# A change to a kernel

A Trainium2 kernel in raw Bass. Each change is traced through the code before it is run; then its result is given, and at the end why.

## The inputs

From the reference program:

~~~python
kernel_name = 'mk_sandwich_d2_jaxref_r8_2b9d07'
~~~

The reference program's inputs, by name, type and shape:

~~~text
L0_attn_x: float32 [2, 2048, 128]
L0_attn_W_qkv: float32 [384, 128]
L0_attn_b_qkv: float32 [384]
L0_ffn_router_w: float32 [8, 128]
L0_ffn_w_fc: float32 [8, 512, 128]
L0_ffn_w_proj: float32 [8, 128, 512]
L0_ffn_shared_fc: float32 [512, 128]
L0_ffn_shared_proj: float32 [128, 512]
L1_attn_W_q: float32 [128, 128]
L1_attn_b_q: float32 [128]
L1_attn_W_k: float32 [128, 128]
L1_attn_b_k: float32 [128]
L1_attn_W_v: float32 [128, 128]
L1_attn_b_v: float32 [128]
L1_attn_W_a: float32 [128, 128]
L1_attn_b_a: float32 [128]
L1_ffn_wqkv: float32 [2, 128, 1536]
L1_ffn_q_scale: float32 [2, 64]
L1_ffn_k_scale: float32 [2, 64]
L1_ffn_wo: float32 [2, 512, 128]
L1_ffn_ln_g: float32 [2, 128]
L1_ffn_ln_b: float32 [2, 128]
L1_ffn_w1: float32 [2, 128, 682]
L1_ffn_b1: float32 [2, 682]
L1_ffn_w2: float32 [2, 341, 128]
L1_ffn_b2: float32 [2, 128]
~~~

## The kernel

This version passes the check below. Parts that the changes do not touch are left out, as marked.

~~~python
from contextlib import ExitStack
import numpy as np
import concourse.bass as bass
from concourse import mybir
ALU = mybir.AluOpType
ACT = mybir.ActivationFunctionType
F32 = mybir.dt.float32
BF16 = mybir.dt.bfloat16
F32R = mybir.dt.float32r
AX = mybir.AxisListType.X
P = 128
B, N = 2, 2048
G = 512
NIT = N // G
NC = G // P
E, FF = 8, 512
NF = FF // P
NE = E + 1
H, DH, W = 8, 64, 64
INNER = H * DH
NM = INNER // P
DEPTH = 2
HID = 341
HC = [P, P, HID - 2 * P]
# ... lines 25 to 31 stand in the diff
    c["ident"] = np.eye(P, dtype=np.float32)
    c["mean_w"] = np.full((P, P), 1.0 / P, np.float32)
    c["center_w"] = (np.eye(P) - 1.0 / P).astype(np.float32)
    d = i[None, :] - i[:, None]
    c["decay"] = (np.where(d >= 0, ALPHA ** np.maximum(d, 0), 0.0) / np.sqrt(P)).astype(np.float32)
    c["qdecay"] = np.broadcast_to(ALPHA ** (i + 1.0) / np.sqrt(P), (P, P)).astype(np.float32)
# ... lines 38 to 44 stand in the diff
    before = np.where(k >= q, 0.0, NEG)
    rest = np.concatenate([np.concatenate([own, before], 1), np.concatenate([before, own], 1)], 0)
    first = rest.copy()
    first[:W, W:] = NEG
    c["band"] = np.stack([np.tile(first, (1, 4)), np.tile(rest, (1, 4))], 1).astype(np.float32)
    half = np.arange(0, DH, 2, dtype=np.float32)
    inv = (1.0 / np.float32(10000.0) ** (half / np.float32(DH))).astype(np.float32)
    t = np.arange(N, dtype=np.float32)
    fr = (t[:, None] * inv[None, :]).astype(np.float32)
    base = ((half + np.float32(0.4 * DH)) / np.float32(1.4 * DH)).astype(np.float32)
    power = ((t - N // 2) / np.float32(W // 2)).astype(np.float32)
# ... lines 56 to 60 left out
    c["rot"] = np.stack([lay(cos * sc, False), lay(sin * sc, True), lay(cos / sc, False), lay(sin / sc, True)], 1).astype(np.float32)
    return c
def sandwich_kernel(nc, a, out):
    with ExitStack() as ctx:
        def sb(name, shape, dt=F32):
            return ctx.enter_context(nc.sbuf_tensor(name, shape, dt))
        def sem(name):
            return ctx.enter_context(nc.semaphore(name))
        def sems(phase, names, streams=B):
            return {n: [nc.alloc_semaphore(f"{phase}_{n}_{b}") for b in range(streams)] for n in names.split()}
# ... lines 71 to 73 left out
        NS, PASSES = 2 * B, NIT // 2
        bank = [[ctx.enter_context(nc.psum_tensor(f"bank{b}{i}", [P, G], F32)) for i in range(4)] for b in range(B)]
        two = [(bank[t % B][t // B * 2], bank[t % B][t // B * 2 + 1]) for t in range(NS)]
# ... lines 77 to 82 left out
        cen = {w: sb(f"{w}_cen", [P, B, G]) for w in ("pre", "post")}
        sq = {w: sb(f"{w}_sq", [P, B, G]) for w in ("pre", "post")}
        xn = {w: sb(f"{w}_xn", [P, B, G]) for w in ("pre", "post")}
        sq4 = [sq[w][:, b, :] for w in sq for b in range(B)]
# ... lines 87 to 90 left out
        def group(it, t):
            return t % B, bass.ds((2 * it + t // B) * G, G)
        KEPT, INPUT = INNER + 2 * HID + 3 * P, 2 * 8 * P + INNER
        wl = sb("wl", [P, DEPTH, KEPT])
        wi_hi, wi_lo = (sb(name, [P, INPUT], F32R) for name in ("wi_hi", "wi_lo"))
        def scope():
            stack = ctx.enter_context(ExitStack())
            return stack, lambda name, shape, dt=F32: stack.enter_context(nc.sbuf_tensor(name, shape, dt))
# ... lines 99 to 105 left out
        def ln_names(pre):
            return " ".join(f"{pre}_{s}" for s in LN.split())
        def ln_pe_center(pe, S, pre, t, n, src, psum):
            pe.wait_ge(S[f"{pre}_in"][t], n)
            nc.tensor.matmul(psum[:, :], center_w[:, :], src, start=True, stop=True).then_inc(S[f"{pre}_cen"][t], 1)
        def ln_act_square(act, S, pre, t, n, psum, to):
            act.wait_ge(S[f"{pre}_cen"][t], n)
            nc.scalar.activation(to, psum[:, :], ACT.Square).then_inc(S[f"{pre}_sq"][t], 1)
        def ln_pe_var(pe, S, pre, t, n, psum, squares):
            pe.wait_ge(S[f"{pre}_sq"][t], n)
            nc.tensor.matmul(psum[:, :], mean_w[:, :], squares, start=True, stop=True).then_inc(S[f"{pre}_var"][t], 1)
        def ln_act_rstd(act, S, pre, t, n, psum, to):
            act.wait_ge(S[f"{pre}_var"][t], n)
            nc.scalar.activation(to, psum[:, :], ACT.Ln, bias=eps[:, :]).then_inc(S[f"{pre}_rstd"][t], 1)
            act.wait_ge(S[f"{pre}_rstd"][t], 2 * n - 1)
            nc.scalar.activation(to, to, ACT.Exp, scale=-0.5).then_inc(S[f"{pre}_rstd"][t], 1)
        def ln_dve_scale(dve, S, pre, t, n, dst, psum, rstd):
            dve.wait_ge(S[f"{pre}_rstd"][t], 2 * n)
# ... lines 124 to 130 stand in the diff
        s_moe = sem("s_moe")
        s_set = sem("s_set")
        s_layers = sem("s_layers")
        s_input = sem("s_input")
        s_rot = sem("s_rot")
        s_band = sem("s_band")
        vec = sb("vec", [P, DEPTH, 13])
        pair_ones = sb("pair_ones", [P, P])
        eps6 = sb("eps6", [P, 1])
        ten_ln2 = sb("ten_ln2", [P, 1])
        zero = sb("zero", [P, 1])
        causal = sb("causal", [P, P])
        w_g = sb("w_g", [P, 4 * P])
        b_g = sb("b_g", [P, 3])
        nb_gate = sb("nb_gate", [P, 1])
        b_v = sb("b_v", [P, P])
        experts_scope, sbe = scope()
        wfc = sbe("wfc", [P, NE * FF])
# ... lines 149 to 157 left out
        with nc.Block() as block:
            @block.sync
            def _(sp):
                def load_x(half):
                    for b in range(B):
                        cols = slice(half * N // 2, (half + 1) * N // 2)
                        sp.dma_start(x[:, b, cols], a["xT"][:, b * N:(b + 1) * N][:, cols]).then_inc(s_x, 16)
                load_x(0)
                for t, name in loads0:
                    sp.dma_start(t[:, :], a[name]).then_inc(s_loaded, 16)
                sp.dma_start(w_a[:, :], a["wqkvT"]).then_inc(s_loaded, 16)
# ... lines 169 to 184 left out
            def _(dve):
                nc.vector.memset(eps[:, :], 1e-5).then_inc(s_set, 1)
                nc.vector.memset(eps6[:, :], 1e-6).then_inc(s_set, 1)
                nc.vector.memset(zero[:, :], 0.0).then_inc(s_set, 1)
                nc.vector.memset(ten_ln2[:, :], float(10 * np.log(2.0))).then_inc(s_set, 1)
                dve.wait_ge(s_loaded, 16 * (len(loads0) + 3))
                nc.vector.tensor_copy(ident_bf[:, :], ident[:, :]).then_inc(s_set, 1)
        S = sems("lin", ln_names("pre") + " qkT qk qg kv kvb kw scores dstate probs o " + ln_names("post") + " done", NS)
# ... lines 193 to 196 left out
        kv = [kvs[:, t, :, :] for t in range(NS)]
# ... lines 198 to 201 left out
        with nc.Block() as block:
            @block.tensor
            def _(pe):
                with pe.Fori(0, PASSES) as it:
                    n = it + 1
                    for t in range(NS):
                        b, cols = group(it, t)
# ... lines 209 to 214 left out
                        nc.tensor.matmul(two[t][1][:, :], w_a[:, P:2 * P], xn4[t], start=True, stop=True).then_inc(S["qk"][t], 1)
# ... lines 216 to 248 left out
            def _(dve):
# ... lines 250 to 281 left out
            def _(act):
                nc.scalar.preload_act_table_set(LN_EXP)
                with act.Fori(0, PASSES) as it:
# ... lines 285 to 289 left out
                    for t in range(NS):
                        act.wait_ge(S["qk"][t], n)
                        nc.scalar.activation(qT[t], two[t][0][:, :], ACT.Identity, bias=b_qk[:, 0:1]).then_inc(S["qkT"][t], 1)
                        nc.scalar.activation(kT[t], two[t][1][:, :], ACT.Identity, bias=b_qk[:, 1:2]).then_inc(S["qkT"][t], 1)
                    for t in range(NS):
                        act.wait_ge(S["kvb"][t], 2 * n)
                        nc.scalar.activation(chunks(kw[t]), kv[t][:, :, 0:P], ACT.Copy, scale=kdecay[:, 0:1]).then_inc(S["kw"][t], 1)
# ... lines 297 to 299 left out
                    for t in range(NS):
                        ln_act_square(act, S, "post", t, n, two[t][0], sq4[t])
                    for t in range(NS):
                        ln_act_rstd(act, S, "post", t, n, two[t][1], sq4[t])
            @block.gpsimd
            def _(pool):
                for t in range(NS):
                    nc.gpsimd.sem_inc(S["pre_in"][t], 1)
                pool.wait_ge(s_x, 2 * 16 * B)
                for t in range(NS):
                    nc.gpsimd.sem_inc(S["pre_in"][t], PASSES - 1)
                with pool.Fori(0, PASSES) as it:
                    n = it + 1
                    for t in range(NS):
                        pool.wait_ge(S["qkT"][t], 2 * n)
                        nc.gpsimd.tensor_tensor(chunks(qg[t]), chunks(qT[t]), over_chunks(qdecay), ALU.mult).then_inc(S["qg"][t], 1)
                    for t in range(NS):
                        b, cols = group(it, t)
                        pool.wait_ge(S["post_out"][t], n)
# ... lines 319 to 333 stand in the diff
        HALVES = range(0, NF // 2), range(NF // 2, NF)
        PRE_CENTER, PRE_VAR = 4, 6
        def started(q):
            return not isinstance(q, int) or q > 0
        with nc.Block() as block:
            @block.tensor
            def _(pe):
                def hidden(b, q, k, chunks=range(NF)):
                    e = ORDER[k]
                    for j in chunks:
                        if started(q) or j >= 2:
                            pe.wait_ge(S["relu"][b], q * NF + j - 1)
                        product(bank[b][j % 2][:, :], w_hi[:, e * FF + j * P:e * FF + (j + 1) * P],
                                w_lo[:, e * FF + j * P:e * FF + (j + 1) * P], in_hi[:, b, :], in_lo[:, b, :]
                                ).then_inc(S["fc"][b], 1)
                def project(b, q, k, part=range(NC)):
                    if part[0] == 0:
                        if started(q):
                            pe.wait_ge(S["acc"][b], q)
                        pe.wait_ge(S["hid"][b], q * NF + NF)
# ... lines 354 to 357 left out
                    if part[-1] == NC - 1:
                        mm.then_inc(S["proj"][b], 1)
                def pre_center(b, g, first=False):
                    if not first:
                        pe.wait_ge(S["sub"][b], g)
                    nc.tensor.matmul(bank[b][3][:, :], center_w[:, :], x[:, b, tok(g)], start=True, stop=True
                                     ).then_inc(S["pre_cen"][b], 1)
# ... lines 365 to 369 left out
                def logits(b, n):
                    pe.wait_ge(S["done"][b], n)
                    for c in range(NC):
                        mm = nc.tensor.matmul(bank[b][3][:, c * E:(c + 1) * E], xn["pre"][:, b, c * P:(c + 1) * P],
                                              router[:, :], start=True, stop=True)
# ... lines 375 to 409 left out
                for b in range(B):
                    pe.wait_ge(S["in_lo"][b], 1)
                    pe.wait_ge(S["w_lo"][0], 1)
                    hidden(b, 0, 0)
                project(0, 0, 0)
                pe.wait_ge(S["w_lo"][0], NE)
                with pe.Fori(0, NIT - 1) as it:
                    n = it + 1
                    experts(it, True)
                    for b in range(B):
                        turn(b, it, it + 2)
                        if b == 0:
                            pe.wait_ge(S["in_lo"][0], n + 1)
# ... lines 423 to 425 left out
                    pe.wait_ge(S["in_lo"][1], n + 1)
# ... lines 427 to 430 left out
                experts(NIT - 1, False)
                for b in range(B):
                    turn(b, NIT - 1, NIT)
                for b in range(B):
                    post_center(b, NIT)
                for b in range(B):
# ... lines 437 to 473 stand in the diff
                def square(b, q, chunks=range(NF)):
                    for j in chunks:
                        dve.wait_ge(S["relu"][b], q * NF + j + 1)
                        if started(q) and j == 0:
                            dve.wait_ge(S["proj"][b], q)
                        nc.vector.tensor_tensor(hid[:, b, j, :], relu[:, b, j, :], relu[:, b, j, :], ALU.mult
                                                ).then_inc(S["hid"][b], 1)
# ... lines 481 to 483 left out
                def scale(w, b, n):
                    dve.wait_ge(S[f"{w}_rstd"][b], 2 * n)
                    nc.vector.tensor_tensor(xn[w][:, b, :], cen[w][:, b, :], sq[w][:, b, :], ALU.mult
                                            ).then_inc(S[f"{w}_out"][b], 1)
                def rest(b, n):
                    dve.wait_ge(S["in_hi"][b], n)
                    nc.vector.tensor_tensor(in_lo[:, b, :], xn["pre"][:, b, :], in_hi[:, b, :].bitcast(F32), ALU.subtract
                                            ).then_inc(S["in_lo"][b], 1)
                def start_sum(b, q, g):
                    dve.wait_ge(S["proj"][b], q + 1)
                    if started(q):
                        dve.wait_ge(S["accT"][b], g)
                        dve.wait_ge(S["acc"][b], q)
                    nc.vector.tensor_copy(acc[:, b, :, :], bank[b][2][:, :].rearrange("p (c d) -> p c d", c=NC)
                                          ).then_inc(S["acc"][b], 1)
                def combine(b, g, k):
                    q = g * NE + k
# ... lines 501 to 513 stand in the diff
                    for k in range(1, NE):
                        q = g * NE + k
                        square(0, q)
                        combine(1, g, k - 1)
                        square(1, q)
                        for b in range(B):
                            if more and k == PRE_CENTER + 1:
                                keep("pre", b, g + 2)
                            if more and k == NE - 1:
                                dve.wait_ge(S["fc"][b], (g + 1) * NE * NF)
# ... lines 524 to 538 left out
                with dve.Fori(0, NIT - 1) as it:
# ... lines 540 to 546 left out
                    for b in range(B):
                        dve.wait_ge(S["done"][b], n)
# ... lines 549 to 552 left out
                for b in range(B):
                    dve.wait_ge(S["done"][b], NIT)
                    scale("post", b, NIT)
            @block.scalar
            def _(act):
                nc.scalar.preload_act_table_set(LN_EXP)
                def rectify(b, q, chunks=range(NF)):
                    for j in chunks:
                        act.wait_ge(S["fc"][b], q * NF + j + 1)
                        if started(q):
                            act.wait_ge(S["hid"][b], q * NF + j - NF + 1)
                        nc.scalar.activation(relu[:, b, j, :], bank[b][j % 2][:, :], ACT.Relu).then_inc(S["relu"][b], 1)
                def centred_square(w, b, n):
                    act.wait_ge(S[f"{w}_cen"][b], n)
                    if w == "pre" and started(n - 1):
                        act.wait_ge(S["pre_out"][b], n - 1)
                    nc.scalar.activation(sq[w][:, b, :], bank[b][3][:, :], ACT.Square).then_inc(S[f"{w}_sq"][b], 1)
                def experts(g, more):
# ... lines 571 to 580 stand in the diff
                            if more and k == PRE_VAR + 1:
                                ln_act_rstd(act, S, "pre", b, g + 2, bank[b][3], sq["pre"][:, b, :])
                            if more and k == NE - 1:
                                high(b, g + 2)
                def high(b, n):
                    act.wait_ge(S["pre_out"][b], n)
                    nc.scalar.activation(in_hi[:, b, :], xn["pre"][:, b, :], ACT.Copy).then_inc(S["in_hi"][b], 1)
# ... lines 588 to 596 stand in the diff
                act.wait_ge(s_moe, 32)
                high_weights(0)
                for b in range(B):
                    centred_square("pre", b, 1)
                for b in range(B):
                    ln_act_rstd(act, S, "pre", b, 1, bank[b][3], sq["pre"][:, b, :])
                for b in range(B):
# ... lines 604 to 608 left out
                with act.Fori(0, NIT - 1) as it:
# ... lines 610 to 620 left out
                for b in range(B):
                    take(b, NIT)
                for b in range(B):
                    centred_square("post", b, NIT)
                for b in range(B):
                    ln_act_rstd(act, S, "post", b, NIT, bank[b][3], sq["post"][:, b, :])
            @block.gpsimd
            def _(pool):
                for b in range(B):
                    nc.gpsimd.sem_inc(S["done"][b], 1)
                for k in range(NE):
                    e = slice(ORDER[k] * FF, (ORDER[k] + 1) * FF)
                    pool.wait_ge(S["w_hi"][0], k + 1)
                    nc.gpsimd.tensor_tensor(w_lo[:, e], wfc[:, e], w_hi[:, e].bitcast(F32), ALU.subtract).then_inc(S["w_lo"][0], 1)
                with pool.Fori(0, NIT) as it:
                    for b in range(B):
                        pool.wait_ge(S["post_out"][b], it + 1)
# ... lines 638 to 644 stand in the diff
            @block.tensor
            def _(pe):
                with pe.Fori(0, PASSES) as it:
                    n = it + 1
                    for t in range(NS):
                        b, cols = group(it, t)
                        ln_pe_center(pe, S, "pre", t, n, x[:, b, cols], two[t][0])
                    for t in range(NS):
                        ln_pe_var(pe, S, "pre", t, n, two[t][1], sq4[t])
                    for t in range(NS):
                        pe.wait_ge(S["pre_out"][t], n)
# ... lines 656 to 659 left out
                        mm.then_inc(S["kv"][t], 1)
                    for t in range(NS):
                        pe.wait_ge(S["expd"][t], n)
                        nc.tensor.matmul(two[t][0][:, :], w_g[:, 0:P], xn4[t], start=True, stop=True)
                        pe.wait_ge(S["v"][t], n)
                        nc.tensor.matmul(two[t][1][:, :], w_g[:, P:2 * P], xn4[t], start=True, stop=True).then_inc(S["qk"][t], 1)
                    for t in range(NS):
                        pe.wait_ge(S["qv"][t], 2 * n)
            @block.vector
            def _(dve):
                with dve.Fori(0, PASSES) as it:
                    n = it + 1
                    for t in range(NS):
                        ln_dve_scale(dve, S, "pre", t, n, xn4[t], two[t][0], sq4[t])
                    for t in range(NS):
                        b, cols = group(it, t)
                        dve.wait_ge(S["kv"][t], n)
                        dve.wait_ge(S["expd"][t], n)
                        nc.vector.tensor_tensor(chunks(vs[:, b, cols]), chunks(two[t][1][:, :]), over_chunks(b_v), ALU.add
                                                ).then_inc(S["v"][t], 1)
                    for t in range(NS):
                        b, cols = group(it, t)
                        nc.vector.tensor_scalar(cen4[t], cen4[t], 1.0, None, ALU.add).then_inc(S["plus"][t], 1)
                        dve.wait_ge(S["plus"][t], n)
                        nc.vector.reciprocal(la[:, b, cols], cen4[t]).then_inc(S["A"][t], 1)
            @block.scalar
            def _(act):
                nc.scalar.preload_act_table_set(LN_EXP)
                with act.Fori(0, PASSES) as it:
                    n = it + 1
                    for t in range(NS):
                        ln_act_square(act, S, "pre", t, n, two[t][0], sq4[t])
                    for t in range(NS):
                        ln_act_rstd(act, S, "pre", t, n, two[t][1], sq4[t])
                    for t in range(NS):
                        act.wait_ge(S["kv"][t], n)
                        nc.scalar.activation(cen4[t], two[t][0][:, :], ACT.Exp, bias=nb_gate[:, 0:1], scale=-1.0).then_inc(S["expd"][t], 1)
                    for t in range(NS):
                        b, cols = group(it, t)
                        act.wait_ge(S["qk"][t], n)
                        nc.scalar.activation(qs_[:, b, cols], two[t][0][:, :], ACT.Relu, bias=b_g[:, 0:1]).then_inc(S["qv"][t], 1)
                        nc.scalar.activation(ks_[:, b, cols], two[t][1][:, :], ACT.Relu, bias=b_g[:, 1:2]).then_inc(S["qv"][t], 1)
                    for t in range(NS):
                        b, cols = group(it, t)
                        act.wait_ge(S["A"][t], n)
                        nc.scalar.activation(la[:, b, cols], la[:, b, cols], ACT.Ln, bias=eps6[:, :]).then_inc(S["la"][t], 1)
            @block.gpsimd
            def _(pool):
                for t in range(NS):
                    nc.gpsimd.sem_inc(S["pre_in"][t], PASSES)
        release(S)
        S = sems("gla", "eL wk v wkt wktok scores dstate probs nd plus rec init " + ln_names("post") + " done", NS)
# ... lines 712 to 717 left out
        with nc.Block() as block:
            @block.tensor
            def _(pe):
                pe.wait_ge(S["init"][1], 1)
                with pe.Fori(0, PASSES) as it:
                    n = it + 1
                    for t in range(NS):
                        b, first = t % B, (2 * it + t // B) * G
# ... lines 726 to 744 left out
                    for t in range(NS):
                        b, first = t % B, (2 * it + t // B) * G
# ... lines 747 to 762 left out
            def _(dve):
# ... lines 764 to 767 left out
                with dve.Fori(0, PASSES) as it:
                    n = it + 1
                    for t in range(NS):
                        b, cols = group(it, t)
# ... lines 772 to 796 left out
            def _(act):
                nc.scalar.preload_act_table_set(LN_EXP)
                for b in range(B):
                    act.wait_ge(S["sum"][b], 1)
                with act.Fori(0, PASSES) as it:
                    n = it + 1
                    for t in range(NS):
                        b, cols = group(it, t)
                        nc.scalar.activation(cen4[t], la[:, b, cols], ACT.Exp).then_inc(S["eL"][t], 1)
                    for t in range(NS):
                        act.wait_ge(S["wkt"][t], n)
                        nc.scalar.activation(wkt[t], two[t][0][:, :], ACT.Copy).then_inc(S["wktok"][t], 1)
                    for t in range(NS):
                        act.wait_ge(S["nd"][t], n)
                        act.wait_ge(S["done"][t], n)
                        nc.scalar.activation(xn4[t], two[t][1][:, :], ACT.Identity, bias=eps6[:, :]).then_inc(S["plus"][t], 1)
                    for t in range(NS):
                        ln_act_square(act, S, "post", t, n, two[t][0], sq4[t])
                    for t in range(NS):
                        ln_act_rstd(act, S, "post", t, n, two[t][1], sq4[t])
            @block.gpsimd
            def _(pool):
                for b in range(B):
                    nc.gpsimd.memset(st3[:, b, NSLOT - 1, :], 0.0).then_inc(S["init"][0], 1)
                nc.gpsimd.memset(ones[:, :], 1.0).then_inc(S["init"][1], 1)
                for t in range(NS):
                    nc.gpsimd.sem_inc(S["done"][t], 1)
                with pool.Fori(0, PASSES) as it:
                    for t in range(NS):
                        b, cols = group(it, t)
                        nc.gpsimd.tensor_copy(v3[t], vs[:, b, cols]).then_inc(S["v"][t], 1)
                    for t in range(NS):
                        b, cols = group(it, t)
                        pool.wait_ge(S["post_out"][t], it + 1)
                        nc.gpsimd.tensor_tensor(x[:, b, cols], x[:, b, cols], xn4[t], ALU.add).then_inc(S["done"][t], 1)
        release(S)
        gated_scope.close()
        LO, HI = slice(0, DH), slice(DH, P)
        y = [sb(f"stream{i}", [P, B, N + 1]) for i in range(2)]
        qr = sb("qr", [P, B, NM, G])
        kr = sb("kr", [P, B, NM, W + G])
        vt = sb("vt", [P, B, NC, INNER])
        vb = sb("vb", [P, B, NC + 1, INNER])
        y1 = sb("y1", [P, B, G + 1])
        rot = sb("rot", [P, 4, G])
        band = sb("band_bf", [P, NIT, G], BF16)
        prob = [cen["pre"], sq["pre"]]
# ... lines 844 to 846 left out
        u = [xn["pre"], xn["post"]]
        VALUE = [0, 3, 0]
        hn = cen["pre"]
        small = sb("small", [P, B, 4, H])
        queries = qr[:, :, :, :].rearrange("p b m g -> p (b m g)")
        raw, band_f32 = queries[:, 0:INPUT], queries[:, INPUT:INPUT + 2 * G]
# ... lines 853 to 911 stand in the diff
                at[0] += width
                return wl[:, l, at[0] - width:at[0]]
            w_o = part(INNER).rearrange("p (m w) -> p m w", m=NM)
            w_1 = part(2 * HID)
            w_2 = part(3 * P).rearrange("p (m w) -> p m w", m=3)
            PIECE = 4 * P
            PIECES = [0, 4, 1, 2, 3]
            def w_in(first, width):
                return wi_hi[:, first:first + width], wi_lo[:, first:first + width]
            VALUES_AT = {1: (0,), 3: (1,), 6: (2,), 7: (3,)}
            w_v = w_in(2 * 8 * P, INNER)
            S = sems(f"layer{l}", "w_hi w_lo nokeys go hs_hi hs_lo xy sqr nrm r rotd t3 qk halo v vcp sc0 sc1 mx0 mx1 ex0 ex1 rec0 rec1 pn0 pn1 pt0 pt1 ptc0 ptc1 pv oc wo y1 fold hn ag gl u w2 y2 "
                     + ln_names("mid"))
# ... lines 925 to 928 left out
            with nc.Block() as block:
                @block.sync
                def _(sp):
                    with sp.Fori(0, NIT) as it:
                        n = it + 1
                        for b in range(B):
                            sp.wait_ge(S["vcp"][b], NC * it + 1)
                            sp.dma_start(vb[HI, b, 0, :], vb[HI, b, NC, :]).then_inc(s_last[b], 16)
                        for h in range(2):
                            first, end = h * NC // 2, (h + 1) * NC // 2
                            for b in range(B):
                                sp.wait_ge(S["vcp"][b], NC * it + end)
                                sp.dma_start(vb[LO, b, first:end, :], vt[LO, b, first:end, :]).then_inc(s_vb[b][h], 16)
                                if h == 1:
                                    sp.wait_ge(s_last[b], 16 * n)
                                sp.dma_start(vb[HI, b, first + 1:end + 1, :], vt[HI, b, first:end, :]).then_inc(s_vb[b][h], 16)
                        for b in range(B):
                            sp.wait_ge(S["rotd"][b], 16 * n)
                        sp.dma_start(rot[:, :, :], a["rot"][:, :, bass.ds((n % NIT) * G, G)]).then_inc(s_rot, 16)
# ... lines 948 to 955 left out
                def _(pe):
                    def scores(b, p, c, band_of_chunk):
                        to = bank[b][p]
                        rows = slice(p * DH, (p + 1) * DH)
# ... lines 960 to 975 left out
                    def values(it, b, p, c):
                        pe.wait_ge(S[f"ptc{p}"][b], it * NC + c + 1)
                        rows = slice(p * DH, (p + 1) * DH)
# ... lines 979 to 1017 left out
                                nc.tensor.matmul(bank[b][2][:, :], pair_ones[:, :], sq["pre"][:, b, :], start=True, stop=True
                                                 ).then_inc(S["nrm"][b], 1)
# ... lines 1020 to 1076 left out
                def _(dve):
# ... lines 1078 to 1099 left out
                    with dve.Fori(0, NIT) as it:
# ... lines 1101 to 1108 left out
                                nc.vector.scalar_tensor_tensor(xn["pre"][:, b, :], bank[b][1][:, :], vec[:, l, s0 + 1:s0 + 2],
                                                               rot[:, t0 + 1, :], ALU.mult, ALU.mult).then_inc(S["rotd"][b], 1)
                                dve.wait_ge(S["sqr"][b], it * 8 + m + 1)
                                nc.vector.scalar_tensor_tensor(cen["pre"][:, b, :], bank[b][0][:, :], vec[:, l, s0:s0 + 1],
                                                               rot[:, t0, :], ALU.mult, ALU.mult).then_inc(S["rotd"][b], 1)
# ... lines 1114 to 1153 left out
                            nc.vector.scalar_tensor_tensor(hn[:, b, :], bank[b][0][:, :], vec[:, l, 4:5], sq["pre"][:, b, :],
                                                           ALU.mult, ALU.mult).then_inc(S["hn"][b], 1)
                        for j in range(3):
                            for b in range(B):
                                rows = slice(0, HC[j])
# ... lines 1159 to 1172 left out
                def _(act):
# ... lines 1174 to 1182 left out
                    with act.Fori(0, NIT) as it:
# ... lines 1184 to 1225 left out
                        for j in range(3):
                            for b in range(B):
                                rows = slice(0, HC[j])
# ... lines 1229 to 1235 left out
                def _(pool):
                    for b in range(B):
                        pool.wait_ge(S["nokeys"][b], 1)
                    with pool.Fori(0, NIT) as it:
                        n = it + 1
                        for b in range(B):
                            pool.wait_ge(S["xy"][b], it * 8 + 1)
                            nc.gpsimd.sem_inc(S["go"][b], 1)
                            nc.gpsimd.tensor_copy(kr[:, b, :, 0:W], kr[:, b, :, G:W + G]).then_inc(S["halo"][b], 1)
                        for m in range(8):
                            for b in range(B):
                                pool.wait_ge(S["rotd"][b], (it * 8 + m + 1) * 2)
                                nc.gpsimd.tensor_tensor(cen["pre"][:, b, :], cen["pre"][:, b, :], xn["pre"][:, b, :], ALU.add
                                                        ).then_inc(S["t3"][b], 1)
            release(S)
        S = sems("end", ln_names("post") + " half done", NS)
        yf = y[DEPTH % 2]
        s_out = sem("s_out")
        with nc.Block() as block:
            @block.sync
            def _(sp):
                for i in range(PASSES):
                    for t in range(NS):
                        first = (2 * i + t // B) * G
                        sp.wait_ge(S["done"][t], i + 2)
                        sp.dma_start(out[:, t % B * N + first:t % B * N + first + G], x[:, t % B, first:first + G]).then_inc(s_out, 16)
                sp.wait_ge(s_out, 16 * NS * PASSES)
            @block.tensor
            def _(pe):
                with pe.Fori(0, PASSES) as it:
                    n = it + 1
                    for t in range(NS):
                        ln_pe_center(pe, S, "post", t, n, cen4[t], two[t][0])
                    for t in range(NS):
                        ln_pe_var(pe, S, "post", t, n, two[t][1], sq4[t])
            @block.vector
            def _(dve):
                with dve.Fori(0, PASSES) as it:
                    n = it + 1
                    for t in range(NS):
                        ln_dve_scale(dve, S, "post", t, n, xn4[t], two[t][0], sq4[t])
            @block.scalar
            def _(act):
                with act.Fori(0, PASSES) as it:
                    n = it + 1
                    for t in range(NS):
                        b, first = t % B, (2 * it + t // B) * G
                        act.wait_ge(S["done"][t], n)
                        nc.scalar.activation(cen4[t][LO, :], yf[LO, b, bass.ds(first, G)], ACT.Copy).then_inc(S["half"][t], 1)
                        nc.scalar.activation(cen4[t][HI, :], yf[HI, b, bass.ds(first + 1, G)], ACT.Copy).then_inc(S["post_in"][t], 1)
                    for t in range(NS):
                        ln_act_square(act, S, "post", t, n, two[t][0], sq4[t])
                    for t in range(NS):
                        ln_act_rstd(act, S, "post", t, n, two[t][1], sq4[t])
            @block.gpsimd
            def _(pool):
                for t in range(NS):
                    nc.gpsimd.sem_inc(S["done"][t], 1)
                with pool.Fori(0, PASSES) as it:
                    for t in range(NS):
                        b, cols = group(it, t)
                        pool.wait_ge(S["post_out"][t], it + 1)
                        nc.gpsimd.tensor_tensor(x[:, b, cols], x[:, b, cols], xn4[t], ALU.add).then_inc(S["done"][t], 1)
def kernel(**inputs):
# ... lines 1300 to 1311 left out
    wl, wi = [], []
# ... lines 1313 to 1336 left out
    fc = np.concatenate([f["L0_ffn_w_fc"], f["L0_ffn_shared_fc"][None]], 0)
# ... lines 1338 to 1347 left out
~~~

## The check

Each version is built for the chip and then run in the instruction-level simulator with its race detector on. The run must end, and the outputs must be finite and agree with the reference within bounds. A version can fail by a data race, a semaphore race, a deadlock, NaN or inf, wrong values, a read of memory that it has not written, or a refusal by the build. The simulator fills memory that was never written with NaN and refuses most reads of bytes that still belong to an earlier tile. The race detector takes semaphore waits and drains, with what follows from them, as order. Queue order serves between TensorE's matmuls and transposes, except in the row-tile case below; on another engine it does not order a compute instruction's write after an earlier compute instruction's read, whatever the distance. It also counts as data races, when nothing orders them, two engines on one PSUM bank and 32-partition quadrant, reads included; two matmuls from different row tiles of one tiling mode into one bank and quadrant; and two Pool instructions in which different Q7 cores both read or both write the same 16 partitions, the cores being counted from each operand's start partition. A wait on an engine's compute instruction covers its earlier compute instructions. Most reads of SBUF or PSUM bytes last written under another tensor's name are refused, padding included.

## Change 1, to the kernel above

~~~diff
--- before.py
+++ after.py
@@ -25,7 +25,6 @@
 ALPHA = 0.99
 NEG = -1.0e30
 LN_EXP = "natural_log_exp_and_others"
-STAGES = 4
 def constants():
     i = np.arange(P)
     c = {}
@@ -38,7 +37,7 @@
     c["kdecay"] = (ALPHA ** (P - 1.0 - i)).astype(np.float32)[:, None]
     c["causal"] = (d >= 0).astype(np.float32)
     c["pair_ones"] = np.kron(np.eye(2), np.ones((DH, DH))).astype(np.float32)
-    c["rank"] = np.broadcast_to(E - np.arange(E, dtype=np.float32), (P, NC, E)).copy()
+    c["rank"] = np.broadcast_to(E - np.arange(E, dtype=np.float32), (P, B * NC, E)).copy()
     q = np.arange(W)[:, None]
     k = np.arange(W)[None, :]
     own = np.where(k <= q, 0.0, NEG)
@@ -124,7 +123,7 @@
             nc.vector.tensor_tensor(dst, psum[:, :], rstd, ALU.mult).then_inc(S[f"{pre}_out"][t], 1)
         b_qk = sb("b_qk", [P, 2])
         router = sb("router", [P, E])
-        rank = sb("rank", [P, NC, E])
+        rank = sb("rank", [P, B * NC, E])
         s_loaded = sem("s_loaded")
         s_later = sem("s_later")
         s_x = sem("s_x")
@@ -319,15 +318,15 @@
                         nc.gpsimd.tensor_tensor(x[:, b, cols], x[:, b, cols], xn4[t], ALU.add).then_inc(S["done"][t], 1)
         release(S)
         linear_scope.close()
-        S = sems("moe", "w_hi w_lo in_hi in_lo pre_cen pre_kept pre_sq pre_var pre_rstd pre_out logits sub expd comb route fc relu hid proj acc accT "
+        S = sems("moe", "w_hi w_lo in_hi in_lo pre_cen pre_kept pre_sq pre_var pre_rstd pre_out logits sub expd route fc relu hid proj acc accT "
                  "post_in post_cen post_kept post_sq post_var post_rstd post_out done")
-        ROUTE = 21
+        ROUTE = 22
         br = sbe("br", [P, B, G])
         relu = sbe("relu", [P, B, NF, G])
         hid = sbe("hid", [P, B, NF, G])
         acc = sbe("acc", [P, B, NC, P])
-        rt = sbe("rt", [P, B, 8, NC, E])
-        rs = sbe("rs", [P, B, 8, NC])
+        rt = sbe("rt", [P, 8, B * NC, E])
+        rs = sbe("rs", [P, 8, B * NC])
         w_hi, w_lo = (sbe(n, [P, NE * FF], F32R) for n in ("w_hi", "w_lo"))
         in_hi, in_lo = (sbe(n, [P, B, G], F32R) for n in ("in_hi", "in_lo"))
         ORDER = [E] + list(range(E))
@@ -437,37 +436,40 @@
                     var("post", b, NIT)
             @block.vector
             def _(dve):
-                def route(b, it):
+                def route(it):
                     done = [0]
                     def step(ins):
                         done[0] += 1
-                        ins.then_inc(S["route"][b], 1)
-                        dve.wait_ge(S["route"][b], it * ROUTE + done[0])
+                        ins.then_inc(S["route"][0], 1)
+                        dve.wait_ge(S["route"][0], it * ROUTE + done[0])
                     def spread(k):
-                        return rs[:, b, k, :][:, :, None].to_broadcast([P, NC, E])
+                        return rs[:, k, :][:, :, None].to_broadcast([P, B * NC, E])
                     def pick(prob, m, eq, t, k, hot):
-                        step(nc.vector.tensor_reduce(rs[:, b, m, :], rt[:, b, prob], AX, ALU.max))
-                        step(nc.vector.tensor_tensor(rt[:, b, eq], rt[:, b, prob], spread(m), ALU.is_equal))
-                        step(nc.vector.tensor_tensor(rt[:, b, t], rt[:, b, eq], rank[:, :, :], ALU.mult))
-                        step(nc.vector.tensor_reduce(rs[:, b, k, :], rt[:, b, t], AX, ALU.max))
-                        step(nc.vector.tensor_tensor(rt[:, b, hot], rt[:, b, t], spread(k), ALU.is_equal))
-                    logits = bank[b][3][:, 0:NC * E].rearrange("p (c e) -> p c e", c=NC)
-                    dve.wait_ge(S["logits"][b], it + 1)
-                    step(nc.vector.tensor_reduce(rs[:, b, 0, :], logits, AX, ALU.max))
-                    nc.vector.tensor_tensor(rt[:, b, 0], logits, spread(0), ALU.subtract).then_inc(S["sub"][b], 1)
-                    dve.wait_ge(S["expd"][b], it + 1)
-                    step(nc.vector.tensor_reduce(rs[:, b, 1, :], rt[:, b, 1], AX, ALU.add))
-                    step(nc.vector.reciprocal(rs[:, b, 2, :], rs[:, b, 1, :]))
-                    step(nc.vector.tensor_tensor(rt[:, b, 2], rt[:, b, 1], spread(2), ALU.mult))
+                        step(nc.vector.tensor_reduce(rs[:, m, :], rt[:, prob], AX, ALU.max))
+                        step(nc.vector.tensor_tensor(rt[:, eq], rt[:, prob], spread(m), ALU.is_equal))
+                        step(nc.vector.tensor_tensor(rt[:, t], rt[:, eq], rank[:, :, :], ALU.mult))
+                        step(nc.vector.tensor_reduce(rs[:, k, :], rt[:, t], AX, ALU.max))
+                        step(nc.vector.tensor_tensor(rt[:, hot], rt[:, t], spread(k), ALU.is_equal))
+                    for b in range(B):
+                        rows = slice(b * NC, (b + 1) * NC)
+                        logits = bank[b][3][:, 0:NC * E].rearrange("p (c e) -> p c e", c=NC)
+                        dve.wait_ge(S["logits"][b], it + 1)
+                        step(nc.vector.tensor_reduce(rs[:, 0, rows], logits, AX, ALU.max))
+                        nc.vector.tensor_tensor(rt[:, 0, rows], logits, rs[:, 0, rows][:, :, None].to_broadcast([P, NC, E]),
+                                                ALU.subtract).then_inc(S["sub"][b], 1)
+                    dve.wait_ge(S["expd"][0], it + 1)
+                    step(nc.vector.tensor_reduce(rs[:, 1, :], rt[:, 1], AX, ALU.add))
+                    step(nc.vector.reciprocal(rs[:, 2, :], rs[:, 1, :]))
+                    step(nc.vector.tensor_tensor(rt[:, 2], rt[:, 1], spread(2), ALU.mult))
                     pick(2, 3, 3, 3, 4, 4)
-                    step(nc.vector.scalar_tensor_tensor(rt[:, b, 5], rt[:, b, 4], -2.0, rt[:, b, 2], ALU.mult, ALU.add))
+                    step(nc.vector.scalar_tensor_tensor(rt[:, 5], rt[:, 4], -2.0, rt[:, 2], ALU.mult, ALU.add))
                     pick(5, 5, 6, 6, 6, 7)
-                    step(nc.vector.tensor_tensor(rs[:, b, 7, :], rs[:, b, 3, :], rs[:, b, 5, :], ALU.add))
-                    step(nc.vector.tensor_scalar(rs[:, b, 6, :], rs[:, b, 7, :], 1e-9, None, ALU.max))
-                    step(nc.vector.reciprocal(rs[:, b, 7, :], rs[:, b, 6, :]))
-                    step(nc.vector.tensor_tensor(rt[:, b, 3], rt[:, b, 4], rt[:, b, 7], ALU.add))
-                    step(nc.vector.tensor_tensor(rt[:, b, 5], rt[:, b, 3], rt[:, b, 2], ALU.mult))
-                    step(nc.vector.tensor_tensor(rt[:, b, 6], rt[:, b, 5], spread(7), ALU.mult))
+                    step(nc.vector.tensor_tensor(rs[:, 7, :], rs[:, 3, :], rs[:, 5, :], ALU.add))
+                    step(nc.vector.tensor_scalar(rs[:, 6, :], rs[:, 7, :], 1e-9, None, ALU.max))
+                    step(nc.vector.reciprocal(rs[:, 7, :], rs[:, 6, :]))
+                    step(nc.vector.tensor_tensor(rt[:, 3], rt[:, 4], rt[:, 7], ALU.add))
+                    step(nc.vector.tensor_tensor(rt[:, 5], rt[:, 3], rt[:, 2], ALU.mult))
+                    step(nc.vector.tensor_tensor(rt[:, 6], rt[:, 5], spread(7), ALU.mult))
                     assert done[0] == ROUTE, done[0]
                 dve.wait_ge(s_later, 16 * (len(loads1) + 2))
                 nc.vector.tensor_scalar(nb_gate[:, :], b_g[:, 2:3], -1.0, None, ALU.mult).then_inc(s_set, 1)
@@ -501,13 +503,13 @@
                     if k == 0:
                         start_sum(b, q, g)
                         return
-                    if k == 1:
-                        route(b, g)
+                    if k == 1 and b == 0:
+                        route(g)
                     dve.wait_ge(S["proj"][b], q + 1)
                     dve.wait_ge(S["acc"][b], q)
                     for c in range(NC):
                         ins = nc.vector.scalar_tensor_tensor(acc[:, b, c, :], bank[b][2][:, c * P:(c + 1) * P],
-                                                             rt[:, b, 6, c, ORDER[k]:ORDER[k] + 1], acc[:, b, c, :],
+                                                             rt[:, 6, b * NC + c, ORDER[k]:ORDER[k] + 1], acc[:, b, c, :],
                                                              ALU.mult, ALU.add)
                     ins.then_inc(S["acc"][b], 1)
                 def experts(g, more):
@@ -571,10 +573,8 @@
                     for k in range(1, NE):
                         for b in range(B):
                             rectify(b, g * NE + k)
-                            if k == 1 and b == 1:
-                                probabilities(0, g)
-                            if k == 2 and b == 0:
-                                probabilities(1, g)
+                        if k == 1:
+                            probabilities(g)
                         for b in range(B):
                             if more and k == PRE_CENTER + 1:
                                 centred_square("pre", b, g + 2)
@@ -588,9 +588,10 @@
                 def high_weights(k):
                     e = slice(ORDER[k] * FF, (ORDER[k] + 1) * FF)
                     nc.scalar.activation(w_hi[:, e], wfc[:, e], ACT.Copy).then_inc(S["w_hi"][0], 1)
-                def probabilities(b, g):
-                    act.wait_ge(S["sub"][b], g + 1)
-                    nc.scalar.activation(rt[:, b, 1], rt[:, b, 0], ACT.Exp).then_inc(S["expd"][b], 1)
+                def probabilities(g):
+                    for b in range(B):
+                        act.wait_ge(S["sub"][b], g + 1)
+                    nc.scalar.activation(rt[:, 1], rt[:, 0], ACT.Exp).then_inc(S["expd"][0], 1)
                 def take(b, n):
                     act.wait_ge(S["accT"][b], n)
                     nc.scalar.activation(br[:, b, :], bank[b][3][:, :], ACT.Copy).then_inc(S["post_in"][b], 1)
@@ -638,7 +639,7 @@
                         nc.gpsimd.tensor_tensor(x[:, b, tok(it)], x[:, b, tok(it)], xn["post"][:, b, :], ALU.add).then_inc(S["done"][b], 1)
         release(S)
         experts_scope.close()
-        S = sems("gate", ln_names("pre") + " qk kv qv expd plus A la v done", NS)
+        S = sems("gate", ln_names("pre") + " qk kv qv expd plus A la v", NS)
         gated_scope, sbg = scope()
         qs_, ks_, la, vs = (sbg(name, [P, B, N]) for name in ("qs", "ks", "la", "vs"))
         with nc.Block() as block:
@@ -853,59 +854,58 @@
         hs_hi, hs_lo = (sb(name, [P, B, G], F32R) for name in ("hs_hi", "hs_lo"))
         NU = 2 * B * NC
         S = sems("start", ln_names("pre"), NS)
-        if STAGES >= 4:
-            with nc.Block() as block:
-                @block.sync
-                def _(sp):
-                    sp.dma_start(band_f32, a["band"].rearrange("p k g -> p (k g)")).then_inc(s_band, 16)
-                    sp.dma_start(raw, a["wi"][0]).then_inc(s_input, 16)
-                    sp.dma_start(rot[:, :, :], a["rot"][:, :, 0:G]).then_inc(s_rot, 16)
-                @block.tensor
-                def _(pe):
-                    with pe.Fori(0, PASSES) as it:
-                        n = it + 1
-                        for t in range(NS):
-                            b, cols = group(it, t)
-                            ln_pe_center(pe, S, "pre", t, n, x[:, b, cols], two[t][0])
-                        for t in range(NS):
-                            ln_pe_var(pe, S, "pre", t, n, two[t][1], sq4[t])
-                        for t in range(NS):
-                            pe.wait_ge(S["pre_out"][t], 2 * n)
-                @block.vector
-                def _(dve):
-                    dve.wait_ge(s_band, 16)
-                    nc.vector.tensor_copy(band[:, 0, :], band_f32[:, 0:G]).then_inc(s_set, 1)
-                    for k in range(1, NIT):
-                        nc.vector.tensor_copy(band[:, k, :], band_f32[:, G:2 * G]).then_inc(s_set, 1)
-                    for b in range(B):
-                        for l in range(2):
-                            nc.vector.memset(y[l][:, b, 0:1], 0.0).then_inc(s_set, 1)
-                        nc.vector.memset(vb[:, b, NC, :], 0.0).then_inc(s_set, 1)
-                    dve.wait_ge(s_set, 6 + NIT + 3 * B)
-                    with dve.Fori(0, PASSES) as it:
-                        n = it + 1
-                        for t in range(NS):
-                            b, first = t % B, (2 * it + t // B) * G
-                            dve.wait_ge(S["pre_rstd"][t], 2 * n)
-                            nc.vector.tensor_tensor(y[0][LO, b, bass.ds(first, G)], two[t][0][LO, :], sq4[t][LO, :], ALU.mult
-                                                    ).then_inc(S["pre_out"][t], 1)
-                            nc.vector.tensor_tensor(y[0][HI, b, bass.ds(first + 1, G)], two[t][0][HI, :], sq4[t][HI, :], ALU.mult
-                                                    ).then_inc(S["pre_out"][t], 1)
-                @block.scalar
-                def _(act):
-                    nc.scalar.preload_act_table_set(LN_EXP)
-                    with act.Fori(0, PASSES) as it:
-                        n = it + 1
-                        for t in range(NS):
-                            ln_act_square(act, S, "pre", t, n, two[t][0], sq4[t])
-                        for t in range(NS):
-                            ln_act_rstd(act, S, "pre", t, n, two[t][1], sq4[t])
-                @block.gpsimd
-                def _(pool):
-                    for t in range(NS):
-                        nc.gpsimd.sem_inc(S["pre_in"][t], PASSES)
+        with nc.Block() as block:
+            @block.sync
+            def _(sp):
+                sp.dma_start(band_f32, a["band"].rearrange("p k g -> p (k g)")).then_inc(s_band, 16)
+                sp.dma_start(raw, a["wi"][0]).then_inc(s_input, 16)
+                sp.dma_start(rot[:, :, :], a["rot"][:, :, 0:G]).then_inc(s_rot, 16)
+            @block.tensor
+            def _(pe):
+                with pe.Fori(0, PASSES) as it:
+                    n = it + 1
+                    for t in range(NS):
+                        b, cols = group(it, t)
+                        ln_pe_center(pe, S, "pre", t, n, x[:, b, cols], two[t][0])
+                    for t in range(NS):
+                        ln_pe_var(pe, S, "pre", t, n, two[t][1], sq4[t])
+                    for t in range(NS):
+                        pe.wait_ge(S["pre_out"][t], 2 * n)
+            @block.vector
+            def _(dve):
+                for b in range(B):
+                    for l in range(2):
+                        nc.vector.memset(y[l][:, b, 0:1], 0.0).then_inc(s_set, 1)
+                    nc.vector.memset(vb[:, b, NC, :], 0.0).then_inc(s_set, 1)
+                with dve.Fori(0, PASSES) as it:
+                    n = it + 1
+                    for t in range(NS):
+                        b, first = t % B, (2 * it + t // B) * G
+                        dve.wait_ge(S["pre_rstd"][t], 2 * n)
+                        nc.vector.tensor_tensor(y[0][LO, b, bass.ds(first, G)], two[t][0][LO, :], sq4[t][LO, :], ALU.mult
+                                                ).then_inc(S["pre_out"][t], 1)
+                        nc.vector.tensor_tensor(y[0][HI, b, bass.ds(first + 1, G)], two[t][0][HI, :], sq4[t][HI, :], ALU.mult
+                                                ).then_inc(S["pre_out"][t], 1)
+                dve.wait_ge(s_band, 16)
+                nc.vector.tensor_copy(band[:, 0, :], band_f32[:, 0:G]).then_inc(s_set, 1)
+                for k in range(1, NIT):
+                    nc.vector.tensor_copy(band[:, k, :], band_f32[:, G:2 * G]).then_inc(s_set, 1)
+                dve.wait_ge(s_set, 6 + NIT + 3 * B)
+            @block.scalar
+            def _(act):
+                nc.scalar.preload_act_table_set(LN_EXP)
+                with act.Fori(0, PASSES) as it:
+                    n = it + 1
+                    for t in range(NS):
+                        ln_act_square(act, S, "pre", t, n, two[t][0], sq4[t])
+                    for t in range(NS):
+                        ln_act_rstd(act, S, "pre", t, n, two[t][1], sq4[t])
+            @block.gpsimd
+            def _(pool):
+                for t in range(NS):
+                    nc.gpsimd.sem_inc(S["pre_in"][t], PASSES)
         release(S)
-        for l in range(DEPTH if STAGES >= 4 else 0):
+        for l in range(DEPTH):
             yin, yout = y[l % 2], y[(l + 1) % 2]
             at = [0]
             def part(width, l=l, at=at):
~~~

### Trace

1. The hunks in order.
 - `STAGES = 4` goes. The later uses `if STAGES >= 4` and `range(DEPTH if STAGES >= 4 else 0)` go with it.
 - Constant and tile `rank`: `[P, NC, E]` becomes `[P, B * NC, E]`, that is [128, 8, 8].
 - MoE semaphores lose `comb`; `ROUTE` goes from 21 to 22; `rt` becomes [P, 8, 8, 8] and `rs` [P, 8, 8].
 - `route(it)` serves both streams, on `S["route"][0]`, `S["expd"][0]`, `S["logits"][b]`, `S["sub"][b]` and `bank[b][3]`.
 - `combine` calls `route` only for `b == 0` and reads `rt[:, 6, b * NC + c, ...]`.
 - ScalarE: one `probabilities(g)` after both `rectify` calls of k = 1, waiting for both `sub`.
 - The gate semaphores lose `done`.
 - Start block: dedented; the VectorE memsets come first, then the loop, then the band copies and the `s_set` wait.

2. Do `rank` and its tile agree? Both give 8 × 8 per partition. `rt[:, eq]` is [P, 8, 8], and `rank[:, :, :]` matches it. Growth is 32 floats, 128 bytes per partition; `rt` and `rs` hold as many bytes as before. No space question arises.

3. Is `ROUTE = 22` right? The two logits reductions give 2. The sum, reciprocal and product bring it to 5. The first pick makes 10, the `-2.0` line 11, the second pick 16, and the last six 22. The subtractions increment `sub`, not `route`. At group 0 the waits run 1 to 22; at group 1, 23 to 44; at group 3, 67 to 88. The assertion holds, and each value has one producer.

4. Are the new shapes legal? `rs[:, 0, rows]` is [P, 4], the reduction of a [P, 4, 8] view of PSUM along X. The subtraction has one PSUM tensor input and one broadcast SBUF input, within the Trainium skill's PSUM limit of one PSUM tensor input. `rt[:, 1]` is [P, 8, 8], reduced into `rs[:, 1, :]` [P, 8]. The combine scalar is [P, 1], with index 0 to 3 for b = 0 and 4 to 7 for b = 1. Indices agree.

5. Are the routing bytes ordered? ScalarE waits `S["sub"][b] >= g + 1` for both b, then writes all of `rt[:, 1]` and increments `expd[0]` once. VectorE waits `expd[0] >= it + 1`. At g = 0 these are 1, 1 and 1; at g = 3, all 4. The next write of `rt[:, 0]` follows the earlier `expd` wait, so the Exp read is closed. The next write of `rt[:, 1]` follows a new `sub`, after the VectorE reads that the `step` waits cover.

6. Could `route(g + 1)` overwrite `rt[:, 6]` while stream 1's last combine of group g still reads it? In trip k = 1, `combine(1, g, k - 1)` runs `start_sum`, which does `dve.wait_ge(S["acc"][b], q)`. That covers the last combine of stream 1 before `combine(0, g, 1)` can reach `route`, if the omitted call of `combine(0, g, k)` follows `square(1, q)`. The step waits before the second pick also cover earlier VectorE instructions. This closes.

7. Does the merged wait close a cycle? VectorE needs `logits[1]` during k = 1, and ScalarE stops before every `rectify` of k = 2. TensorE's `hidden(0, q, 2)` at j = 2 waits for `relu` of that k. If `logits(1, ...)` were issued behind that wait, a deadlock would follow. If it is issued in trip 1, then `square(1, q)` is satisfied, both `sub` arrive and the Exp runs. The calls are in lines 375 to 409, which are left out, so no cycle can be shown. The bank itself is protected: `pre_center` waits `S["sub"][b] >= g`, after both VectorE reads of `bank[b][3]`.

8. Do the removed semaphores leave users? In the printed gate block no line uses `S["done"]`: GpSimd only increments `pre_in`. No printed MoE line uses `comb`. Omitted lines of these blocks are not decided here.

9. Start block counts. Earlier `s_set` increments are five in the setup and one for `nb_gate`, 6 in all. Six memsets and four copies follow: 6 + 4 + 6 = 16, equal to `6 + NIT + 3 * B`. The final wait can be met. `band_f32` is a view of `qr`, filled by the DMA before `dve.wait_ge(s_band, 16)`; the loop does not touch `qr`. The late band copies are harmless.

10. What did the moved `s_set` wait order? Before, it stood between the memsets and the loop. `nc.vector.memset(y[l][:, b, 0:1], 0.0)` with l = 0 writes column 0 on partitions 0 to 127. At it = 0, t = 0, b = 0, first = 0, `y[0][LO, b, bass.ds(first, G)]` writes columns 0 to 511 on partitions 0 to 63. Column 0 of partitions 0 to 63 is written twice. At t = 1 the same holds for b = 1. The HI write starts at column 1 and does not meet the memset.

11. Does another wait order these two writes? The loop waits only `S["pre_rstd"][t] >= 2`. That comes from ScalarE, behind `pre_var` and `pre_cen` of TensorE, behind `pre_in` from `nc.gpsimd.sem_inc`. TensorE's inputs are `x`, `center_w` and `mean_w`. No link waits for a VectorE increment of this block, and `s_set` is waited only after the loop. So neither a semaphore nor a drain orders the memset before the product write.

12. Does the queue order them? The check names waits and drains as order and grants queue order between TensorE instructions. For VectorE it expressly excludes only a write after an earlier read. The Trainium skill's VectorE page says that the engine's DRAIN does not make a read-after-write safe without a semaphore, and measures one intervening operation as enough. It does not say the same of two writes. Five memsets lie between for b = 0 and the time gap is long, so the final values would be right in practice: 0 first, the product later. Only the detector's view of two writes on one queue is open.

13. Later trips: at t = 2, first = 512; at it = 1, first starts at 1024. Neither meets column 0. `y[1]` and `vb` are not written by the loop. The fault is confined to column 0 of `y[0]`, on the first trip of t = 0 and t = 1.

14. Weighing. Routing counts, shapes and reuse close. The unprinted place of `logits(1, ...)` leaves a smaller deadlock risk. The strongest finding is the unordered double write of `y[0]` column 0, met on every schedule once the wait moved behind the loop. Read literally, the check's order rules make that a data race. A detector that accepts queue order for two VectorE writes would let the version pass. The forecast is a data race in the start block, with real doubt.

Verdict before the run: it fails with a data race (chance of passing: 42 in 100).

### Result

The version failed with a data race.

~~~text
RaceCondition: Single-core race (core 0)
WRITE(stream0) without proper synchronization with prior op WRITE(stream0) which is DVE instruction #885, but this WRITE is only synchronized with DVE instructions through #884.
Prior Instruction I-4687 : DVE Memset out=[dt.float32@stream0_set:[[4098, 128], [1, 1]]] mode=Const constant=0  update:S[s_set]++1
Current Instruction I-4703 : DVE TensorTensor out=[dt.float32@stream0_set:R[DVE_tmp_4710][[4098, 64], [1, 512]]] in=[dt.float32@bank00_set:[[512, 64], [1, 512]], dt.float32@pre_sq_set:[[1024, 64], [1, 512]]] op=AluOpType.mult  update:S[start_pre_out_0]++1
~~~

## Trying a fix

Steps 10 and 11 found it. Prior instruction #885 is the `y[0]` column-0 memset; the current `pre_out` product writes `stream0` on 64 partitions, synchronized only through #884. A wait on `s_set` must stand before the loop, counting six earlier increments and six memsets.

~~~diff
--- before.py
+++ after.py
@@ -878,4 +878,5 @@
                         nc.vector.memset(y[l][:, b, 0:1], 0.0).then_inc(s_set, 1)
                     nc.vector.memset(vb[:, b, NC, :], 0.0).then_inc(s_set, 1)
+                dve.wait_ge(s_set, 6 + 3 * B)
                 with dve.Fori(0, PASSES) as it:
                     n = it + 1
~~~

The new wait asks for 6 + 3 * 2 = 12, which the last memset supplies, so every memset precedes the loop's products. The four band copies increment `s_set` only after this wait and bring it to the final 16, so neither a deadlock nor a semaphore race arises. The MoE block ran before this one in program order, but a fault in the merged routing or in the later layers could still have been hidden. Chance of passing: 90 in 100.

The patched version passed the check.

The run confirms that a wait for 12 before the loop closes the race and that no second fault shows in the simulator; the version was not run on a chip. The patch cures the fault. It keeps the band copies after the loop and gives up only the start of the loop before the memsets complete. "must stand before the loop" is too strong: zeroing `y[0]` column 0 only on the `HI` partitions would also remove the double write.

## Why change 1 failed

The rule comes from the check, which takes waits and drains as order, and from the message: a VectorE write needs one of them after an earlier VectorE write of the same bytes. Before the change, `dve.wait_ge(s_set, 6 + NIT + 3 * B)` stood between the memsets and the loop and gave that order.

On a chip, likely only the checker objects: the Trainium skill's VectorE page describes a pipeline flush between operations, and five memsets lie between; not run.

The trace in hindsight. The forecast of a data race was right. Steps 10 and 11 decided it and hold: the double write of column 0 and the missing link from the memset to the loop. Step 11's list of TensorE inputs leaves out `sq4[t]`, which `ln_pe_var` reads and ScalarE writes, so the link is still missing.

The result settles step 12's open doubt: the detector does not accept VectorE queue order for two writes, even with five memsets between. Steps 6, 7 and 8 leaned on left-out lines: the call of `combine(0, g, k)`, the place of `logits(1, ...)`, and users of the removed semaphores. The patched version keeps that routing code and passes, so in the simulator step 7's suspected deadlock is absent.

To carry over. When a semaphore wait is moved past a loop, list every earlier read and write that it covered. Check whether the loop writes any of those bytes, or reads any that were written, on the same VectorE queue too. Unless both are TensorE matmuls or transposes, this detector requires such a pair of compute instructions to be ordered by waits or drains, or by what follows from them.
